# A change to a kernel

A Trainium2 kernel in raw Bass. Each change is traced through the code before it is run; then its result is given, and at the end why.

## The inputs

The reference program's inputs, by name, type and shape:

~~~text
x: float32 [16, 100, 256]
ctx_768: float32 [16, 361, 192]
mask_BxS2_bk0: bool [16, 361]
g_xattn: float32 [4]
g_ffn: float32 [4]
L0_xattn_ln_x_g: float32 [192]
L0_xattn_ln_x_b: float32 [192]
L0_xattn_ln_l_g: float32 [256]
L0_xattn_ln_l_b: float32 [256]
L0_xattn_qn_g: float32 [64]
L0_xattn_kn_g: float32 [64]
L0_xattn_Wq: float32 [256, 256]
L0_xattn_Wkv: float32 [512, 192]
L0_xattn_Wlkv: float32 [512, 256]
L0_xattn_Wo: float32 [256, 256]
L0_xattn_bo: float32 [256]
L0_ffn_router_w: float32 [256, 8]
L0_ffn_router_b: float32 [8]
L0_ffn_w1: float32 [8, 256, 2048]
L0_ffn_b1: float32 [8, 2048]
L0_ffn_w2: float32 [8, 1024, 256]
L0_ffn_b2: float32 [8, 256]
L1_xattn_Wq: float32 [256, 512]
L1_xattn_Wk: float32 [192, 512]
L1_xattn_Wv: float32 [192, 512]
L1_xattn_Wo: float32 [512, 256]
L1_xattn_bo: float32 [256]
L1_ffn_Ws1: float32 [256, 128]
L1_ffn_Ws2: float32 [128, 256]
L1_ffn_W1: float32 [8, 256, 128]
L1_ffn_W2: float32 [8, 128, 256]
L1_ffn_Wr: float32 [256, 8]
L2_xattn_Wq: float32 [256, 256]
L2_xattn_Wk: float32 [256, 192]
L2_xattn_Wv: float32 [256, 192]
L2_xattn_Wo: float32 [256, 256]
L2_xattn_bo: float32 [256]
L2_ffn_gate_w: float32 [8, 256]
L2_ffn_weight: float32 [8, 256, 256]
L3_xattn_ln1_g: float32 [256]
L3_xattn_ln1_b: float32 [256]
L3_xattn_ln2_g: float32 [192]
L3_xattn_ln2_b: float32 [192]
L3_xattn_Wq: float32 [256, 256]
L3_xattn_bq: float32 [256]
L3_xattn_Wk: float32 [192, 256]
L3_xattn_bk: float32 [256]
L3_xattn_Wv: float32 [192, 256]
L3_xattn_bv: float32 [256]
L3_xattn_Wo: float32 [256, 256]
L3_xattn_bo: float32 [256]
L3_ffn_slot_init: float32 [64, 256]
L3_ffn_w1: float32 [512, 128]
L3_ffn_b1: float32 [128]
L3_ffn_w2: float32 [128, 64]
L3_ffn_b2: float32 [64]
L3_ffn_tau: float32 [1]
L3_ffn_Wih: float32 [768, 256]
L3_ffn_Whh: float32 [768, 256]
L3_ffn_bih: float32 [768]
L3_ffn_bhh: float32 [768]
L3_ffn_wq: float32 [256, 64]
L3_ffn_bq: float32 [64]
L3_ffn_wk: float32 [256, 64]
L3_ffn_bk: float32 [64]
L3_ffn_wv: float32 [256, 256]
L3_ffn_bv: float32 [256]
L3_ffn_ln_g: float32 [256]
L3_ffn_ln_b: float32 [256]
L3_ffn_wvp: float32 [256, 256]
L3_ffn_bvp: float32 [256]
L3_ffn_wo: float32 [256, 256]
L3_ffn_bo: float32 [256]
~~~

## The kernel

This version passes the check below. Parts that the changes do not touch are left out, as marked.

~~~python
from contextlib import ExitStack
import concourse.bass as bass
from concourse import mybir
ALU = mybir.AluOpType
ACT = mybir.ActivationFunctionType
F32 = mybir.dt.float32
U8 = mybir.dt.uint8
U32 = mybir.dt.uint32
I32 = mybir.dt.int32
AXX = mybir.AxisListType.X
B, T, D = 16, 100, 256
NC, DC = 361, 192
P = 128
NCH = 3
LAST = NC - (NCH - 1) * P
NKP = NCH * P
CW = (P, DC - P)
LN_EPS = 1e-5
FAR = -1.0e30
HEADS = (4, 8, 4, 1)
HWID = (64, 64, 64, 256)
# ... lines 22 to 32 stand in the diff
E0, HID0 = 8, 1024
TILES0 = (B * T - E0) // P + E0
STEPS0 = -(-B * T // P)
# ... lines 36 to 41 stand in the diff
class Named:
    def __init__(self, **by_name):
        self.by_name = by_name
    def __getattr__(self, name):
        return self.by_name[name]
def signals(nc, ctx, phase, names):
    return Named(**{n: ctx.enter_context(nc.semaphore(f"{phase}_{n}")) for n in names.split()})
class Signal:
    def __init__(self, sem, before):
        self.sem, self.before = sem, before
# ... lines 52 to 58 stand in the diff
    counts.update(ctx_in0=16 * B, ctx_in1=16 * B, mask_in0=8 * B * (L == 0), mask_in1=8 * B * (L == 0), cleared=1)
    return counts
def wait_for(eng, signal, count):
    if isinstance(count, int) and count <= 0:
        return
    eng.wait_ge(signal.sem, signal.before + count)
def apart(eng):
    eng.nop(nofuse=True)
def wait_count(eng, sem, count):
    if isinstance(count, int) and count <= 0:
        return
    eng.wait_ge(sem, count)
def pipelined(eng, prepare, attend, finish, n=B):
    prepare(0, 0)
    attend(0, 0, True)
    attend(1, 1, True)
    with eng.Fori(1, n // 2 - 1) as i:
        attend(2 * i, 0, True)
        attend(2 * i + 1, 1, True)
# ... lines 78 to 80 left out
def in_turn(eng, one, n=B):
    one(0, 0)
    one(1, 1)
    with eng.Fori(1, n // 2) as i:
        one(2 * i, 0)
        one(2 * i + 1, 1)
def flamingo_kernel(nc, a, out, last_phase=99):
    ctx = ExitStack()
    with ctx:
# ... lines 90 to 93 left out
        X = sb("X", [P, B, D])
        ident = sb("ident", [P, P])
        gates = sb("gates", [P, 8])
        neg_half = sb("neg_half", [P, 32])
# ... lines 98 to 130 left out
        def row(phase, name):
            n = a[name].shape[0]
            w = sb(name, [P, n])
            loads.append((phase, w[:, :], a[name].rearrange("(o n) -> o n", o=1).broadcast_to([P, n])))
# ... lines 135 to 166 left out
        start = signals(nc, ctx, "start", "x_loaded consts gates gates_done neg_half scaled zeros")
# ... lines 168 to 175 left out
        for L in range(4):
            before = {n: sum(raised_by_attention(k)[n] for k in range(L) if 2 * k in BUILT) for n in raised_by_attention(0)}
            at.append(Named(**{n: Signal(sem, before[n]) for n, sem in shared.by_name.items()}))
        mx0 = signals(nc, ctx, "routed", "ln_x rstd_x x_turned x_copied logits route "
                      "xr_copied ranks places zeroed scattered rows_in0 rows_in1 w1_in0 w1_in1 w2_in0 w2_in1 rows_turned rows_copied value gate sigmoid hidden out "
                      "y_copied y_stored0 y_stored1 gathered resid")
        mx1 = signals(nc, ctx, "squared", "ln_x rstd_x x_turned x_copied logits route exped ones hidden relu squared masked "
                      "h_turned h_copied out resid")
        mx2 = signals(nc, ctx, "linear", "ln_x rstd_x x_turned x_copied logits route exped out combined resid")
        mx3 = signals(nc, ctx, "slots", "w_in consts const_sums ln_x rstd_x x_turned x_copied hidden gelu logits picked "
# ... lines 186 to 196 left out
        QK = [area.take(5, D) for _ in range(2)]
        QKsq = area.take(5, D)
# ... lines 199 to 211 left out
        ss = [area.take(20) for _ in range(2)]
        rr = [area.take(20) for _ in range(2)]
# ... lines 214 to 290 left out
        for dst, n in ((Sbih, "bih"), (Sbhh, "bhh"), (Sb2, "b2"), (Sbv, "bv"), (Sbvp, "bvp"), (Sbo, "bo"), (TAU[:, 0:1], "tau")):
            src = a["F3_" + n]
            slot_loads.append((dst, src.rearrange("(o n) -> o n", o=1).broadcast_to([P, src.shape[0]])))
# ... lines 294 to 309 left out
        def _(sp):
            sp.dma_start(X[0:T, :, :], a["x"].rearrange("b t d -> t b d")).then_inc(start.x_loaded, 16)
            sp.dma_start(ident[:, :], a["ident"]).then_inc(start.consts, 16)
            sp.dma_start(gates[:, :], a["gates"].rearrange("(o n) -> o n", o=1).broadcast_to([P, 8])).then_inc(start.gates, 16)
# ... lines 314 to 317 left out
            sp.dma_start(sorted_x.rearrange("(i p) d -> p i d", p=P),
                         zeros[:, :].rearrange("p (o d) -> p o d", o=1).broadcast_to([P, TILES0, D])).then_inc(mx0.zeroed, 16)
# ... lines 320 to 323 left out
            def attention(L):
# ... lines 325 to 328 left out
                def load(t, j):
                    bt = bass.ds(t, 1)
                    if L in (0, 3):
                        wait_for(sp, s.ln_ctx, 10 * (t - 1))
# ... lines 333 to 340 left out
                        if L == 0:
                            wait_for(sp, s.mask_row, t - 1)
                            apart(sp)
                            sp.dma_start(M8[j][0:T, :], a["mask"][bt, :].broadcast_to([T, NC])
                                         ).then_inc((s.mask_in0, s.mask_in1)[j].sem, 16)
                    else:
                        wait_for(sp, s.proj, STEPS[L] * (t - 1))
# ... lines 348 to 357 left out
                with sp.Fori(1, B // 2) as i:
                    load(2 * i, 0)
                    load(2 * i + 1, 1)
            def routed_experts():
# ... lines 362 to 366 left out
                def load(i, j):
# ... lines 368 to 376 left out
                    if isinstance(i, int) and i == 0:
# ... lines 378 to 383 left out
                    sp.dma_start(B2[j][:, :], a["F0_b2"][one, :].broadcast_to([P, D])).then_inc((s.w2_in0, s.w2_in1)[j], 16)
# ... lines 385 to 391 left out
                with sp.Fori(1, TILES0 // 2) as i:
# ... lines 393 to 410 left out
                    sp.dma_start(dst, src).then_inc(mx3.w_in, 16)
            for p in phases:
                if p % 2 == 0:
                    attention(p // 2)
                else:
                    (routed_experts, squared_experts, linear_experts, slot_mixer)[p // 2]()
            begin(sp, None)
            for p in range(8):
                if n_loads[p]:
                    sp.wait_ge(loaded[p], 16 * n_loads[p])
            sp.dma_start(out.rearrange("b t d -> t b d"), X[0:T, :, :]).then_inc(stored, 16)
            sp.wait_ge(stored, 16)
        @block.gpsimd
        def _(pool):
            nc.gpsimd.memset(zeros[:, :], 0.0).then_inc(start.zeros, 1)
            nc.gpsimd.memset(ones[:, :], 1.0).then_inc(start.zeros, 1)
            nc.gpsimd.memset(neg_half[:, :], -0.5).then_inc(start.neg_half, 1)
            pool.wait_ge(start.neg_half, 1)
            def attention(L):
                s = at[L]
                begin(pool, 2 * L)
                def prepare(t, j):
                    def ln_ctx():
                        wait_for(pool, s.ln_ctx, 10 * t + 7)
                        nc.gpsimd.tensor_tensor(rs[j][:, 0:3], rs[j][:, 0:3], neg_half[:, 0:3], ALU.pow
                                                ).then_inc(s.rstd_ctx.sem, 1)
                    def ln_x(k):
                        wait_for(pool, s.ln_x, 4 * (NORMS[L] * t + k) + 3)
                        nc.gpsimd.tensor_tensor(rs[j][0:T, 3:4], rs[j][0:T, 3:4], neg_half[0:T, 0:1], ALU.pow
                                                ).then_inc(s.rstd_x.sem, 1)
                    if L in (0, 3):
                        ln_ctx()
# ... lines 443 to 451 stand in the diff
                begin(pool, p)
                pool.wait_ge(s.ln_x, 2 * B + 1)
                nc.gpsimd.tensor_tensor(Frs[0:T, :], Frs[0:T, :], neg_half[0:T, 0:B], ALU.pow).then_inc(s.rstd_x, 1)
                if last:
                    end(pool)
            def routed_experts():
                s = mx0
                rstd_x(s, 1, last=False)
                pool.wait_ge(s.places, PLACED)
                pool.wait_ge(s.zeroed, 16)
                for t in range(B):
                    nc.gpsimd.indirect_dma_start(sorted_x, bass.IndirectOffsetOnAxis(PI[0:T, t:t + 1], 0), XR0[0:T, t, :],
                                                 None).then_inc(s.scattered, 16)
                pool.wait_ge(s.scattered, 16 * B)
                pool.wait_ge(s.y_stored0, 8 * TILES0)
                pool.wait_ge(s.y_stored1, 8 * TILES0)
                for t in range(B):
                    nc.gpsimd.indirect_dma_start(XR0[0:T, t, :], None, sorted_y,
                                                 bass.IndirectOffsetOnAxis(PI[0:T, t:t + 1], 0)).then_inc(s.gathered, 16)
# ... lines 471 to 475 left out
            def slot_mixer():
                s = mx3
                rstd_x(s, 7, last=False)
                def one(u, k):
                    pool.wait_ge(s.y_stats, 4 * (u + 1))
                    nc.gpsimd.tensor_tensor(pair[k].yrs[:, :], pair[k].yrs[:, :], neg_half[:, 0:1], ALU.pow
                                            ).then_inc(s.rstd_y, 1)
                with pool.Fori(0, B // 4) as i:
# ... lines 484 to 492 left out
        def _(act):
# ... lines 494 to 498 left out
            def attention(L):
                s = at[L]
                H, W, NK = HEADS[L], HWID[L], KEYS[L]
                scale = float(W) ** -0.5
# ... lines 503 to 508 left out
                def step(t, j, n):
                    src = J_bank[(j * STEPS[L] + n) % 2]
                    wait_for(act, s.proj, STEPS[L] * t + n + 1)
                    kind = n
                    if L == 0:
# ... lines 514 to 521 left out
                        elif n in (3, 4, 5, 6):
                            nc.scalar.copy(QK[j][:, n - 3, :], src[:, 0:D])
                            ins = nc.scalar.copy(vv(0, j)[:, n - 3, :], src[:, D:2 * D])
                        elif n == 7:
                            ins = nc.scalar.copy(QK[j][0:T, 4, :], src[0:T, 0:D])
# ... lines 527 to 564 left out
                    ins.then_inc(s.copied.sem, 1)
                def exp(t, j, h):
                    n = H * t + h
                    k = (H * j + h) % 2
# ... lines 569 to 579 left out
                def prepare(t, j):
                    for n in range(STEPS[L]):
                        step(t, j, n)
                def attend(t, j, more):
                    exp(t, j, 0)
                    if H > 1:
                        exp(t, j, 1)
                    if not (isinstance(t, int) and t == 0):
                        o_copy(t - 1, 1 - j)
                    for h in range(H):
                        if more:
                            for n in GROUPS[L][h]:
                                step(t + 1, 1 - j, n)
                        if h + 2 < H:
                            exp(t, j, h + 2)
                pipelined(act, prepare, attend, o_copy)
# ... lines 596 to 603 left out
            def routed_experts():
# ... lines 605 to 607 left out
                in_turn(act, lambda t, j: x_copy(s, t, j))
# ... lines 609 to 612 left out
                def tile(i, j, more):
# ... lines 614 to 619 left out
                    if more:
# ... lines 621 to 623 left out
            def squared_experts():
# ... lines 625 to 631 left out
                def prepare(t, j):
                    x_copy(s, t, j)
                    exp_difference(s, 9, t, j)
                    for g in range(3):
                        hidden(t, j, g)
                def attend(t, j, more):
                    if more:
                        prepare(t + 1, 1 - j)
                pipelined(act, prepare, attend, lambda t, j: None)
                end(act)
            def linear_experts():
                s = mx2
                begin(act, 5)
                def prepare(t, j):
                    x_copy(s, t, j)
                    exp_difference(s, 11, t, j)
                in_turn(act, prepare)
                end(act)
            def slot_mixer():
# ... lines 651 to 653 left out
                def prepare(t, j):
                    x_copy(s, t, j)
                def attend(t, j, more):
                    act.wait_ge(s.hidden, t + 1)
                    if isinstance(t, int) and t == 0:
                        act.wait_ge(s.consts, 9)
                    nc.scalar.activation(HG[j][:, :], bank[1 + j][:, 0:T], ACT.Gelu, bias=Sb1[:, 0:1]).then_inc(s.gelu, 1)
                    if more:
                        prepare(t + 1, 1 - j)
                pipelined(act, prepare, attend, lambda t, j: None)
# ... lines 664 to 706 left out
                with act.Fori(0, B // 4) as i:
# ... lines 708 to 717 left out
        def _(dve):
            dve.wait_ge(start.gates_done, 1)
            dve.wait_ge(start.x_loaded, 16)
            def attention(L):
                s = at[L]
                H, W, NK, CH = HEADS[L], HWID[L], KEYS[L], CHUNKS[L]
                begin(dve, 2 * L)
                for j in range(2):
                    if L in (0, 3):
                        nc.vector.memset(C[j][96:P, NCH - 1, :], 0.0)
                    if L == 0:
                        nc.vector.memset(XT[j][:, :, T:P], 0.0)
                        nc.vector.memset(QK[j][96:P, 4, :], 1.0)
# ... lines 731 to 740 left out
                def ln_ctx_stats(t, j):
                    wait_for(dve, (s.ctx_in0, s.ctx_in1)[j], 32 * (t // 2 + 1))
                    b = 10 * t
                    for c in range(NCH):
                        nc.vector.bn_stats(st6[j][:, c, :], C[j][:, c, :]).then_inc(s.ln_ctx.sem, 1)
                    wait_for(dve, s.ln_ctx, b + 3)
                    apart(dve)
                    for c in range(NCH):
                        nc.vector.bn_aggr(mv[j][:, c, :], st6[j][:, c, :]).then_inc(s.ln_ctx.sem, 1)
                    wait_for(dve, s.ln_ctx, b + 6)
                    nc.vector.tensor_scalar(rs[j][:, 0:3], mv[j][:, 0:3, 1], LN_EPS, None, ALU.add).then_inc(s.ln_ctx.sem, 1)
                def ln_ctx_norm(t, j):
                    wait_for(dve, s.rstd_ctx, t + 1)
                    for c in range(NCH):
                        nc.vector.tensor_scalar(CNorm[j][:, c, :], C[j][:, c, :], mv[j][:, c, 0:1], rs[j][:, c:c + 1],
                                                ALU.subtract, ALU.mult).then_inc(s.ln_ctx.sem, 1)
                def ln_x(t, j, k):
                    b = 4 * (NORMS[L] * t + k)
                    src = X[0:T, bass.ds(t, 1), :] if k == 0 else XN[j][0:T, :]
                    dst = XN[j] if k == 0 else XN2[j]
                    if k:
                        wait_for(dve, s.ln_x, b)
                    nc.vector.bn_stats(st6[j][0:T, 3, :], src).then_inc(s.ln_x.sem, 1)
                    wait_for(dve, s.ln_x, b + 1)
                    apart(dve)
                    nc.vector.bn_aggr(mv[j][0:T, 3, :], st6[j][0:T, 3, :]).then_inc(s.ln_x.sem, 1)
                    wait_for(dve, s.ln_x, b + 2)
                    nc.vector.tensor_scalar(rs[j][0:T, 3:4], mv[j][0:T, 3, 1:2], LN_EPS, None, ALU.add).then_inc(s.ln_x.sem, 1)
                def ln_x_norm(t, j, k):
                    src = X[0:T, bass.ds(t, 1), :] if k == 0 else XN[j][0:T, :]
                    dst = XN[j] if k == 0 else XN2[j]
                    wait_for(dve, s.rstd_x, NORMS[L] * t + k + 1)
                    nc.vector.tensor_scalar(dst[0:T, :], src, mv[j][0:T, 3, 0:1], rs[j][0:T, 3:4],
                                            ALU.subtract, ALU.mult).then_inc(s.ln_x.sem, 1)
                def mask_row(t, j):
                    wait_for(dve, (s.mask_in0, s.mask_in1)[j], 16 * (t // 2 + 1))
# ... lines 777 to 797 stand in the diff
                    wait_for(dve, s.scores, n + 1)
                    if L == 0:
                        if h == 0:
                            wait_for(dve, s.mask_row, t + 1)
                        sc = S_bank[k][0:T, 0:NK]
                        apart(dve)
                        nc.vector.tensor_tensor_reduce(out=sc, in0=sc, in1=MR[j][0:T, :, :].rearrange("p c n -> p (c n)"),
                                                       scale=1.0, scalar=-3.0e38, op0=ALU.add, op1=ALU.max,
                                                       accum_out=pmax[k][0:T, :]).then_inc(s.maxed.sem, 1)
                        wait_for(dve, s.maxed, 2 * n + 1)
                        nc.vector.tensor_scalar(nmax[k][0:T, :], pmax[k][0:T, :], -1.0, None, ALU.mult).then_inc(s.maxed.sem, 1)
                    else:
                        nc.vector.tensor_reduce(nmax[k][0:T, :], S_bank[k][0:T, 0:NK], axis=AXX, op=ALU.max,
                                                negate=True).then_inc(s.maxed.sem, 1)
                def probs_copy(t, j, h):
                    n = H * t + h
                    k = (H * j + h) % 2
                    wait_for(dve, s.probs_turned, n + 1)
                    wait_for(dve, s.pv, n - 1)
                    nc.vector.tensor_copy(PT[k][:, 0:CH, :], PT_bank[k][:, 0:CH * T].rearrange("p (c t) -> p c t", c=CH)
                                          ).then_inc(s.probs_copied.sem, 1)
                def o_scale(t, j):
                    wait_for(dve, s.pv, H * (t + 1))
                    wait_for(dve, s.o_turned, t)
                    nc.vector.reciprocal(rinv[0:T, 0:H], rsum[j][0:T, 0:H]).then_inc(s.o_scaled.sem, 1)
                    wait_for(dve, s.o_scaled, 2 * t + 1)
                    if H == 1:
                        nc.vector.scalar_tensor_tensor(O[0:T, 0:W], O_bank[0:T, 0:W], rinv[0:T, 0:1], bv3[0:T, :],
                                                       ALU.mult, ALU.add).then_inc(s.o_scaled.sem, 1)
                    else:
                        nc.vector.tensor_tensor(O[0:T, 0:H * W].rearrange("p (h w) -> p h w", h=H),
                                                O_bank[0:T, 0:H * W].rearrange("p (h w) -> p h w", h=H),
                                                rinv[0:T, 0:H].rearrange("p (h o) -> p h o", o=1).broadcast_to([T, H, W]),
                                                ALU.mult).then_inc(s.o_scaled.sem, 1)
                def residual(t, j):
                    wait_for(dve, s.out, t + 1)
                    nc.vector.tensor_tensor(RO[0:T, :], R_bank[0:T, 0:D], bo[L][0:T, :], ALU.add).then_inc(s.resid.sem, 1)
                    wait_for(dve, s.resid, 2 * t + 1)
                    xt = X[0:T, bass.ds(t, 1), :].rearrange("p o d -> p (o d)")
                    nc.vector.scalar_tensor_tensor(xt, RO[0:T, :], gates[0:T, L:L + 1], xt, ALU.mult, ALU.add
                                                   ).then_inc(s.resid.sem, 1)
                def norms(t, j):
                    if L in (0, 3):
                        ln_ctx_stats(t, j)
# ... lines 842 to 874 stand in the diff
            def x_stats(s):
                for t in range(B):
                    nc.vector.bn_stats(Fst6[0:T, t, :], X[0:T, t, :]).then_inc(s.ln_x, 1)
                dve.wait_ge(s.ln_x, B)
                for t in range(B):
                    nc.vector.bn_aggr(Fmv[0:T, t, :], Fst6[0:T, t, :]).then_inc(s.ln_x, 1)
                dve.wait_ge(s.ln_x, 2 * B)
                nc.vector.tensor_scalar(Frs[0:T, :], Fmv[0:T, :, 1], LN_EPS, None, ALU.add).then_inc(s.ln_x, 1)
                dve.wait_ge(s.rstd_x, 1)
            def x_norm(s, t, j):
                wait_count(dve, s.x_turned, t - 1)
                nc.vector.tensor_scalar(FX[j][0:T, :], X[0:T, bass.ds(t, 1), :].rearrange("p o d -> p (o d)"),
                                        Fmv[0:T, bass.ds(t, 1), 0:1].rearrange("p o n -> p (o n)"),
                                        Frs[0:T, bass.ds(t, 1)], ALU.subtract, ALU.mult).then_inc(s.ln_x, 1)
            def choose(s, n, t, j, bias=None):
                b = n * t
                dve.wait_ge(s.logits, t + 1)
                if bias is None:
# ... lines 893 to 910 left out
            def routed_experts():
# ... lines 912 to 915 left out
                def prepare(t, j):
                    x_norm(s, t, j)
                    dve.wait_ge(s.ln_x, 2 * B + 1 + t + 1)
                    nc.vector.tensor_copy(XR0[0:T, bass.ds(t, 1), :].rearrange("p o d -> p (o d)"), FX[j][0:T, :]
                                          ).then_inc(s.xr_copied, 1)
                def attend(t, j, more):
                    if more:
                        prepare(t + 1, 1 - j)
# ... lines 924 to 926 left out
                pipelined(dve, prepare, attend, lambda t, j: None)
# ... lines 928 to 936 left out
                nc.vector.tensor_tensor(OH[0:T, :, :], iota[0:T, :].rearrange("p (o e) -> p o e", o=1).broadcast_to([T, B, E0]),
                                        I1[0:T, :].rearrange("p (b o) -> p b o", o=1).broadcast_to([T, B, E0]),
                                        ALU.is_equal).then_inc(s.route, 1)
                def wide(v, dims):
                    return v.broadcast_to([P, *dims])
# ... lines 942 to 957 left out
                nc.vector.reduce_sum(NT[0][:, :], GT[:, :, :], axis=AXX).then_inc(s.places, 1)
# ... lines 959 to 973 left out
                nc.vector.reduce_sum(TX[0][:, :], TE[:, :, :], axis=AXX).then_inc(s.places, 1)
                nc.vector.tensor_scalar(NT[2][:, :], NT[1][:, :], float(P), None, ALU.mult).then_inc(s.places, 1)
# ... lines 976 to 979 left out
                nc.vector.tensor_tensor(PLACE[0:T, :, :], PLACE[0:T, :, :],
                                        NT[2][0:T, :].rearrange("p (o e) -> p o e", o=1).broadcast_to([T, B, E0]),
# ... lines 982 to 984 left out
                nc.vector.tensor_tensor(PLACE[0:T, :, :], PLACE[0:T, :, :], OH[0:T, :, :], ALU.mult).then_inc(s.places, 1)
                dve.wait_ge(s.places, 27)
                nc.vector.reduce_sum(PF[0:T, :], PLACE[0:T, :, :], axis=AXX).then_inc(s.places, 1)
# ... lines 988 to 990 left out
                def tile(i, j):
                    for f in range(HID0 // P):
# ... lines 993 to 997 left out
                        nc.vector.scalar_tensor_tensor(AC[:, f, :], bank[4 + f % 2][:, 0:P], B1[j][:, f:f + 1],
                                                       SG[f % 2][:, :], ALU.add, ALU.mult).then_inc(s.hidden, 1)
# ... lines 1000 to 1002 left out
                in_turn(dve, tile, TILES0)
                dve.wait_ge(s.gathered, 16 * B)
                nc.vector.scalar_tensor_tensor(X[0:T, :, :], XR0[0:T, :, :], gates[0:T, 4:5], X[0:T, :, :], ALU.mult, ALU.add
                                               ).then_inc(s.resid, 1)
                end(dve)
            def squared_experts():
# ... lines 1009 to 1016 left out
                def route(t, j):
# ... lines 1018 to 1021 left out
                    nc.vector.tensor_scalar(WF[j][0:T, 1:9], iota[0:T, :], IF[j][0:T, 0:1], ED[j][0:T, 4:5],
                                            ALU.is_equal, ALU.mult).then_inc(s.route, 1)
                    dve.wait_ge(s.route, 9 * t + 9)
                def mask(t, j, g):
                    dve.wait_ge(s.squared, 3 * t + g + 1)
                    v = SQ[g][0:T, :].rearrange("p (e n) -> p e n", e=3)
                    w = WF[j][0:T, 3 * g:3 * g + 3].rearrange("p (e o) -> p e o", o=1).broadcast_to([T, 3, HID1])
                    nc.vector.tensor_tensor(v, v, w, ALU.mult).then_inc(s.masked, 1)
# ... lines 1030 to 1033 left out
                def residual(t, j):
                    dve.wait_ge(s.out, t + 1)
                    xt = X[0:T, bass.ds(t, 1), :].rearrange("p o d -> p (o d)")
                    nc.vector.scalar_tensor_tensor(xt, bank[7][0:T, 0:D], gates[0:T, 5:6], xt, ALU.mult, ALU.add
                                                   ).then_inc(s.resid, 1)
                def prepare(t, j):
                    x_norm(s, t, j)
                    route(t, j)
                    for g in range(3):
                        mask(t, j, g)
                def attend(t, j, more):
                    if more:
# ... lines 1046 to 1048 left out
                    if more:
# ... lines 1050 to 1052 left out
                    if more:
                        mask(t + 1, 1 - j, 1)
                        mask(t + 1, 1 - j, 2)
                pipelined(dve, prepare, attend, lambda t, j: None)
                end(dve)
            def linear_experts():
# ... lines 1059 to 1063 left out
                def route(t, j):
                    choose(s, 11, t, j)
                    first_weight(s, 11, t, j)
                    nc.vector.tensor_tensor(ED[j][0:T, 4:5], ED[j][0:T, 1:2], ED[j][0:T, 3:4], ALU.mult).then_inc(s.route, 1)
                    nc.vector.tensor_scalar(WF[j][0:T, 0:8], iota[0:T, :], IF[j][0:T, 0:1], ED[j][0:T, 3:4],
                                            ALU.is_equal, ALU.mult).then_inc(s.route, 1)
                    dve.wait_ge(s.route, 11 * t + 8)
                    nc.vector.tensor_scalar(WB[j][0:T, :], iota[0:T, :], IF[j][0:T, 1:2], ED[j][0:T, 4:5],
                                            ALU.is_equal, ALU.mult).then_inc(s.route, 1)
# ... lines 1073 to 1075 left out
                def combine(t, j, g):
                    dve.wait_ge(s.out, 4 * t + g + 1)
                    for k in range(2):
                        e = 2 * g + k
                        y, w = bank[2 + g][0:T, k * D:(k + 1) * D], WF[j][0:T, e:e + 1]
                        if e == 0:
                            nc.vector.tensor_scalar(ACC[0:T, :], y, w, None, ALU.mult).then_inc(s.combined, 1)
                        else:
                            dve.wait_ge(s.combined, 8 * t + e)
                            nc.vector.scalar_tensor_tensor(ACC[0:T, :], y, w, ACC[0:T, :], ALU.mult, ALU.add
                                                           ).then_inc(s.combined, 1)
                def prepare(t, j):
                    x_norm(s, t, j)
                    route(t, j)
                def attend(t, j, more):
                    if more:
# ... lines 1092 to 1096 left out
                    nc.vector.scalar_tensor_tensor(xt, ACC[0:T, :], gates[0:T, 6:7], xt, ALU.mult, ALU.add
                                                   ).then_inc(s.resid, 1)
                    if more:
                        route(t + 1, 1 - j)
                pipelined(dve, prepare, attend, lambda t, j: None)
                end(dve)
            def slot_mixer():
# ... lines 1104 to 1111 left out
                nc.vector.reduce_sum(MEAN[:, :, :].rearrange("p c o -> p (c o)"), SIT[:, :, 0:NS], axis=AXX
                                     ).then_inc(s.consts, 1)
                nc.vector.tensor_scalar(TAU[:, 1:2], TAU[:, 0:1], -1.0, None, ALU.mult).then_inc(s.consts, 1)
                dve.wait_ge(s.consts, 3)
                nc.vector.tensor_scalar(MEAN[:, :, :], MEAN[:, :, :], 1.0 / NS, None, ALU.mult).then_inc(s.consts, 1)
# ... lines 1117 to 1128 left out
                def pick(t, j):
                    b = 8 * t
                    dve.wait_ge(s.ln_x, 2 * B + 1 + t + 1)
# ... lines 1132 to 1136 left out
                    nc.vector.tensor_scalar(LS[j][0:T, :], LS[j][0:T, :], TAU[0:T, 0:1], None, ALU.mult
# ... lines 1138 to 1151 left out
                    nc.vector.scalar_tensor_tensor(ML[0:T, bass.ds(t, 1), :].rearrange("p o n -> p (o n)"), LR[j][0:T, :],
                                                   FAR, LS[j][0:T, :], ALU.mult, ALU.add).then_inc(s.picked, 1)
                def prepare(t, j):
                    x_norm(s, t, j)
                def attend(t, j, more):
                    if more:
                        prepare(t + 1, 1 - j)
                    pick(t, j)
                pipelined(dve, prepare, attend, lambda t, j: None)
                def alpha(u, k):
# ... lines 1162 to 1165 left out
                    for m in range(2):
                        nc.vector.tensor_scalar(w.ALP[0:T, m, m * NS:(m + 1) * NS], w.AL[0:T, m, :], w.AR[0:T, m:m + 1],
                                                None, ALU.mult).then_inc(s.alpha, 1)
                def pooled(u, k):
# ... lines 1170 to 1175 left out
                    nc.vector.tensor_scalar(w.SU[:, :], bank[4 * k][:, 0:D], w.DEN[:, 0:1], None, ALU.mult
# ... lines 1177 to 1185 left out
                def rz_done(u, k):
                    w = pair[k]
                    dve.wait_ge(s.rz_tanh, u + 1)
                    nc.vector.tensor_scalar(w.RZ[:, :], w.RZ[:, :], 0.5, 0.5, ALU.mult, ALU.add).then_inc(s.rz_done, 1)
                    dve.wait_ge(s.rz_done, 3 * u + 1)
                    nc.vector.tensor_tensor(w.RZ[:, 0:D], w.RZ[:, 0:D], GH[:, 512:768], ALU.mult).then_inc(s.rz_done, 1)
                    dve.wait_ge(s.rz_done, 3 * u + 2)
                    nc.vector.tensor_tensor(w.NN[:, :], w.NN[:, :], w.RZ[:, 0:D], ALU.add).then_inc(s.rz_done, 1)
                def slots_new(u, k):
# ... lines 1195 to 1198 left out
                    nc.vector.tensor_tensor(w.S[:, :], w.S[:, :], w.RZ[:, D:2 * D], ALU.mult).then_inc(s.slots_new, 1)
# ... lines 1200 to 1205 left out
                def masked(u, k):
                    w = pair[k]
                    dve.wait_ge(s.attn, u + 1)
                    nc.vector.scalar_tensor_tensor(w.AT[:, :], bank[4 * k + 2][:, 0:P], float(DQ) ** -0.5, BD[:, :],
                                                   ALU.mult, ALU.add).then_inc(s.masked, 1)
                    dve.wait_ge(s.masked, 2 * u + 1)
                    nc.vector.tensor_reduce(w.AX[:, :], w.AT[:, :], axis=AXX, op=ALU.max, negate=True).then_inc(s.masked, 1)
# ... lines 1213 to 1217 left out
                def y_stats(u, k):
# ... lines 1219 to 1221 left out
                    nc.vector.scalar_tensor_tensor(w.Y[:, :], bank[4 * k + 2][:, 0:D], w.AI[:, 0:1], w.S[:, :],
                                                   ALU.mult, ALU.add).then_inc(s.y_stats, 1)
# ... lines 1224 to 1230 left out
                def y_norm(u, k):
                    w = pair[k]
                    dve.wait_ge(s.rstd_y, u + 1)
                    nc.vector.tensor_scalar(w.Y[:, :], w.Y[:, :], w.ymv[:, 0:1], w.yrs[:, :], ALU.subtract, ALU.mult
# ... lines 1235 to 1239 left out
                def residual(u, k):
                    dve.wait_ge(s.out, u + 1)
                    r = pair[k].RZ[0:T, :].rearrange("p (m d) -> p m d", m=2)
                    nc.vector.tensor_tensor(r, bank[4 * k + 2][0:T, :].rearrange("p (m d) -> p m d", m=2),
                                            Sbo[0:T, :].rearrange("p (o d) -> p o d", o=1).broadcast_to([T, 2, D]), ALU.add
# ... lines 1245 to 1247 left out
                    nc.vector.scalar_tensor_tensor(xt, r, gates[0:T, 7:8], xt, ALU.mult, ALU.add).then_inc(s.resid, 1)
                with dve.Fori(0, B // 4) as i:
# ... lines 1250 to 1260 left out
        def _(pe):
            pe.wait_ge(start.consts, 16)
            def attention(L):
                s = at[L]
                H, W, NK, CH = HEADS[L], HWID[L], KEYS[L], CHUNKS[L]
# ... lines 1266 to 1270 left out
                def step(t, j, n):
                    dst = J_bank[(j * STEPS[L] + n) % 2]
                    wait_for(pe, s.copied, STEPS[L] * t + n - 1)
                    done = STEPS[L] * t
                    mm, tr = nc.tensor.matmul, nc.tensor.transpose
                    def ctx_turn(c):
                        if c == 0:
                            wait_for(pe, s.ln_ctx, 10 * (t + 1))
# ... lines 1279 to 1283 left out
                    def x_turn():
                        wait_for(pe, s.ln_x, 4 * NORMS[L] * (t + 1))
                        src = XN2[j] if NORMS[L] == 2 else XN[j]
                        for c in range(2):
                            ins = tr(dst[:, c * T:(c + 1) * T], src[0:T, c * P:(c + 1) * P], ident[0:T, 0:T])
                        return ins
                    def rows(lhs, parts, w, n_out, m_out):
                        for c in range(2):
                            ins = mm(dst[0:m_out, 0:n_out], lhs(c), w[0:parts[c], c, 0:n_out], start=(c == 0), stop=(c == 1))
                        return ins
                    if L == 0:
                        if n in (0, 1):
                            ins = ctx_turn(n)
                        elif n == 2:
                            ins = x_turn()
                        elif n in (3, 4, 5):
                            wait_for(pe, s.copied, done + 2)
                            k = n - 3
                            ins = rows(lambda c: CT[j][0:CW[c], c, k * P:(k + 1) * P], CW, wkv0, 512, P)
                        elif n == 6:
                            wait_for(pe, s.copied, done + 3)
                            ins = rows(lambda c: XT[j][:, c, :], (P, P), wlkv0, 512, P)
                        elif n == 7:
# ... lines 1307 to 1313 stand in the diff
                            for m in range(2):
                                ins = tr(dst[:, m * T:(m + 1) * T], QK[j][0:T, 4, m * P:(m + 1) * P], ident[0:T, 0:T])
                    else:
                        kind = n
                        if L == 3:
                            kind = n - 2
                            if n in (0, 1):
                                ins = ctx_turn(n)
                        first = done + (3 if L == 3 else 1)
                        if kind == 0:
                            ins = x_turn()
                        elif kind == 1:
                            wait_for(pe, s.copied, first)
                            for m in range(MQ):
                                for c in range(2):
                                    ins = mm(dst[:, m * T:(m + 1) * T], wq[L][:, c, m * P:(m + 1) * P], XT[j][:, c, 0:T],
                                             start=(c == 0), stop=(c == 1))
                        elif 2 <= kind < 2 + MQ:
                            m = kind - 2
# ... lines 1333 to 1340 left out
                    ins.then_inc(s.proj.sem, 1)
                def scores(t, j, h):
                    n = H * t + h
                    k = (H * j + h) % 2
                    wait_for(pe, s.exped, n - 1)
                    if h == 0:
                        wait_for(pe, s.copied, STEPS[L] * (t + 1))
                    if H == 1:
# ... lines 1349 to 1351 left out
                    else:
                        m, b = h // 2, W * (h % 2)
                        ins = nc.tensor.matmul(S_bank[k][0:T, 0:NK], QT[j][b:b + W, m, :], kt(L, j)[b:b + W, m, 0:NK],
                                               start=True, stop=True)
                    ins.then_inc(s.scores.sem, 1)
                def probs_turn(t, j, h):
                    n = H * t + h
                    k = (H * j + h) % 2
                    wait_for(pe, s.exped, n + 1)
                    wait_for(pe, s.probs_copied, n - 1)
                    for c in range(CH):
                        ins = nc.tensor.transpose(PT_bank[k][:, c * T:(c + 1) * T], PR[k][0:T, c, :], ident[0:T, 0:T])
                    ins.then_inc(s.probs_turned.sem, 1)
                def weigh(t, j, h):
                    n = H * t + h
                    k = (H * j + h) % 2
# ... lines 1368 to 1370 left out
                    for c in range(CH):
                        ins = nc.tensor.matmul(O_bank[0:T, h * W:(h + 1) * W], PT[k][:, c, :],
                                               vv(L, j)[:, c, h * W:(h + 1) * W], start=(c == 0), stop=(c == CH - 1))
                    ins.then_inc(s.pv.sem, 1)
                def o_turn(t, j):
                    wait_for(pe, s.o_scaled, 2 * (t + 1))
                    wait_for(pe, s.resid, 2 * t)
                    for m in range(H * W // P):
                        ins = nc.tensor.transpose(R_bank[:, m * T:(m + 1) * T], O[0:T, m * P:(m + 1) * P], ident[0:T, 0:T])
                    ins.then_inc(s.o_turned.sem, 1)
                def project(t, j):
                    wait_for(pe, s.o_copied, t + 1)
                    M = H * W // P
                    for m in range(M):
                        ins = nc.tensor.matmul(R_bank[0:T, 0:D], OT[:, m, :], wo[L][:, m, :], start=(m == 0), stop=(m == M - 1))
                    ins.then_inc(s.out.sem, 1)
                def prepare(t, j):
                    for n in range(STEPS[L]):
                        step(t, j, n)
                def attend(t, j, more):
                    started = not (isinstance(t, int) and t == 0)
                    scores(t, j, 0)
                    if H > 1:
                        scores(t, j, 1)
# ... lines 1395 to 1408 stand in the diff
                    project(t, j)
                pipelined(pe, prepare, attend, finish)
                end(pe)
            def x_turn(s, t, j):
                pe.wait_ge(s.ln_x, 2 * B + 1 + t + 1)
                wait_count(pe, s.x_copied, t)
                for c in range(2):
                    ins = nc.tensor.transpose(bank[0][:, c * T:(c + 1) * T], FX[j][0:T, c * P:(c + 1) * P], ident[0:T, 0:T])
                ins.then_inc(s.x_turned, 1)
            def logits(s, w, n_route, t, j):
                pe.wait_ge(s.x_copied, t + 1)
                wait_count(pe, s.route, n_route * (t - 1) + 1)
                for c in range(2):
                    ins = nc.tensor.matmul(bank[1][0:T, 0:8], FXT[j][:, c, :], w[:, c, :], start=(c == 0), stop=(c == 1))
                ins.then_inc(s.logits, 1)
            def routed_experts():
                s = mx0
                begin(pe, 1)
                pe.wait_ge(loaded[1], 16 * n_loads[1])
                def attend(t, j, more):
                    pe.wait_ge(s.x_copied, t + 1)
                    if more:
# ... lines 1431 to 1445 left out
                def tile(i, j, more):
# ... lines 1447 to 1457 left out
                    if more:
# ... lines 1459 to 1468 left out
            def squared_experts():
# ... lines 1470 to 1494 left out
                def prepare(t, j):
                    x_turn(s, t, j)
                    logits(s, ew1, 9, t, j)
                    for g in range(3):
                        hidden(t, j, g)
                def attend(t, j, more):
# ... lines 1501 to 1503 left out
                    if more:
# ... lines 1505 to 1507 left out
                    if more:
# ... lines 1509 to 1511 left out
                    if more:
                        hidden(t + 1, 1 - j, 1)
                        hidden(t + 1, 1 - j, 2)
                pipelined(pe, prepare, attend, lambda t, j: None)
                end(pe)
            def linear_experts():
# ... lines 1518 to 1527 left out
                def prepare(t, j):
                    x_turn(s, t, j)
                    logits(s, ew2, 11, t, j)
                def attend(t, j, more):
                    for g in range(4):
                        experts(t, j, g)
                        if g == 1 and more:
                            x_turn(s, t + 1, 1 - j)
                    if more:
                        logits(s, ew2, 11, t + 1, 1 - j)
                pipelined(pe, prepare, attend, lambda t, j: None)
                end(pe)
            def slot_mixer():
# ... lines 1541 to 1552 left out
                def prepare(t, j):
                    x_turn(s, t, j)
                def attend(t, j, more):
# ... lines 1556 to 1560 left out
                    if more:
                        prepare(t + 1, 1 - j)
# ... lines 1563 to 1565 left out
                pipelined(pe, prepare, attend, lambda t, j: None)
# ... lines 1567 to 1634 left out
                with pe.Fori(0, B // 4) as i:
# ... lines 1636 to 1681 left out
    for L in range(4):
# ... lines 1683 to 1704 left out
~~~

## The check

Each version is built for the chip and then run in the instruction-level simulator with its race detector on. The run must end, and the outputs must be finite and agree with the reference within bounds. A version can fail by a data race, a semaphore race, a deadlock, NaN or inf, wrong values, a read of memory that it has not written, or a refusal by the build. The simulator fills memory that was never written with NaN and refuses most reads of bytes that still belong to an earlier tile.

## Change 1, to the kernel above

~~~diff
--- before.py
+++ after.py
@@ -22,11 +22,12 @@
 KEYS = (NKP + P, NC, NC, NC)
 CHUNKS = (NCH + 1, NCH, NCH, NCH)
 GROUPS = (
-    ((0, 1, 2), (3, 4, 5), (6, 7), (8, 9, 10)),
+    ((0, 1, 2, 3), (4, 5, 6), (7,), (8, 9, 10)),
     ((0,), (1, 2), (3,), (4,), (5,), (6,), (7,), (8,)),
     ((0, 1), (2, 3), (4, 5), (6,)),
     ((0, 1, 2, 3, 4, 5, 6, 7, 8),),
 )
+EARLY = 2
 STEPS = tuple(sum(len(g) for g in gs) for gs in GROUPS)
 NORMS = (2, 1, 1, 2)
 MAXES = (2, 1, 1, 1)
@@ -36,6 +37,7 @@
 E1, HID1 = 8, 128
 E2 = 8
 NS, TOPS, DQ = 64, 8, 64
+SQUARES_AT, SCALED_AT = (0, 3, 6, 11, 15), (9, 10, 14, 18, 19)
 BUILT = (0, 1, 2, 3, 4, 5, 6, 7)
 PLACED = 29
 WORK = 24600
@@ -52,7 +54,7 @@
 def raised_by_attention(L):
     H, own_ctx = HEADS[L], L in (0, 3)
     per_batch = {"ln_ctx": 10 * own_ctx, "rstd_ctx": own_ctx, "ln_x": 4 * NORMS[L], "rstd_x": NORMS[L],
-                 "proj": STEPS[L], "copied": STEPS[L], "mask_row": L == 0, "qk_rms": 4 * (L == 0), "rqk": L == 0,
+                 "proj": STEPS[L], "copied": STEPS[L], "mask_row": L == 0, "qk_rms": 4 * 5 * (L == 0), "rqk": 5 * (L == 0),
                  "scores": H, "maxed": MAXES[L] * H, "exped": H, "probs_turned": H, "probs_copied": H, "pv": H,
                  "o_scaled": 2, "o_turned": 1, "o_copied": 1, "out": 1, "resid": 2}
     counts = {n: B * int(c) for n, c in per_batch.items()}
@@ -443,9 +445,10 @@
                     for k in range(NORMS[L]):
                         ln_x(k)
                     if L == 0:
-                        wait_for(pool, s.qk_rms, 4 * t + 3)
-                        nc.gpsimd.tensor_tensor(rr[j][:, :], rr[j][:, :], neg_half[:, 0:20], ALU.pow
-                                                ).then_inc(s.rqk.sem, 1)
+                        for k in range(5):
+                            wait_for(pool, s.qk_rms, 20 * t + SQUARES_AT[k] + 3)
+                            nc.gpsimd.tensor_tensor(rr[j][:, 4 * k:4 * k + 4], rr[j][:, 4 * k:4 * k + 4], neg_half[:, 0:4],
+                                                    ALU.pow).then_inc(s.rqk.sem, 1)
                 in_turn(pool, prepare)
                 end(pool)
             def rstd_x(s, p, last=True):
@@ -777,21 +780,22 @@
                     mr = MR[j][0:T, :, :].rearrange("p c n -> p (c n)")
                     nc.vector.tensor_scalar(mr[:, 0:NC], M8[j][0:T, :], -FAR, FAR, ALU.mult, ALU.add
                                             ).then_inc(s.mask_row.sem, 1)
-                def rms(t, j):
-                    wait_for(dve, s.copied, STEPS[L] * t + 8)
-                    b = 4 * t
-                    nc.vector.tensor_tensor(QKsq[:, :, :], QK[j][:, :, :], QK[j][:, :, :], ALU.mult).then_inc(s.qk_rms.sem, 1)
+                def rms(t, j, k):
+                    wait_for(dve, s.copied, STEPS[L] * t + 4 + k)
+                    b = 20 * t + SQUARES_AT[k]
+                    cols = slice(4 * k, 4 * k + 4)
+                    nc.vector.tensor_tensor(QKsq[:, k, :], QK[j][:, k, :], QK[j][:, k, :], ALU.mult).then_inc(s.qk_rms.sem, 1)
                     wait_for(dve, s.qk_rms, b + 1)
-                    nc.vector.reduce_sum(ss[j][:, :], QKsq[:, :, :].rearrange("p c (h w) -> p (c h) w", w=W), axis=AXX
+                    nc.vector.reduce_sum(ss[j][:, cols], QKsq[:, k, :].rearrange("p (h w) -> p h w", w=W), axis=AXX
                                          ).then_inc(s.qk_rms.sem, 1)
                     wait_for(dve, s.qk_rms, b + 2)
-                    nc.vector.tensor_scalar(rr[j][:, :], ss[j][:, :], 1.0 / W, 1e-16, ALU.mult, ALU.max
+                    nc.vector.tensor_scalar(rr[j][:, cols], ss[j][:, cols], 1.0 / W, 1e-16, ALU.mult, ALU.max
                                             ).then_inc(s.qk_rms.sem, 1)
-                def rms_scale(t, j):
-                    wait_for(dve, s.rqk, t + 1)
-                    v = QK[j][:, :, :].rearrange("p c (h w) -> p (c h) w", w=W)
-                    nc.vector.tensor_tensor(v, v, rr[j][:, :].rearrange("p (n o) -> p n o", o=1).broadcast_to([P, 20, W]),
-                                            ALU.mult).then_inc(s.qk_rms.sem, 1)
+                def rms_scale(t, j, k):
+                    wait_for(dve, s.rqk, 5 * t + k + 1)
+                    v = QK[j][:, k, :].rearrange("p (h w) -> p h w", w=W)
+                    r = rr[j][:, 4 * k:4 * k + 4].rearrange("p (n o) -> p n o", o=1).broadcast_to([P, 4, W])
+                    nc.vector.tensor_tensor(v, v, r, ALU.mult).then_inc(s.qk_rms.sem, 1)
                 def maximum(t, j, h):
                     n = H * t + h
                     k = (H * j + h) % 2
@@ -842,33 +846,50 @@
                     ln_x(t, j, 0)
                     if L in (0, 3):
                         ln_ctx_norm(t, j)
-                    if L == 0:
-                        mask_row(t, j)
                     ln_x_norm(t, j, 0)
                     if NORMS[L] == 2:
                         ln_x(t, j, 1)
                         ln_x_norm(t, j, 1)
+                def rms_1(t, j):
+                    rms(t, j, 0)
+                def rms_2(t, j):
+                    rms(t, j, 1)
+                    rms(t, j, 2)
+                    rms_scale(t, j, 0)
+                    rms_scale(t, j, 1)
+                def rms_3(t, j):
+                    rms(t, j, 3)
+                    rms_scale(t, j, 2)
+                def rms_4(t, j):
+                    rms(t, j, 4)
+                    rms_scale(t, j, 3)
+                    rms_scale(t, j, 4)
+                rms_parts = (rms_1, rms_2, rms_3, rms_4)
                 def prepare(t, j):
-                    norms(t, j)
+                    norms(0, 0)
+                    norms(1, 1)
                     if L == 0:
-                        rms(t, j)
-                        rms_scale(t, j)
+                        mask_row(0, 0)
+                        mask_row(1, 1)
+                        for part in rms_parts:
+                            part(0, 0)
                 def attend(t, j, more):
+                    two_more = more and not (isinstance(t, int) and t == B - 2)
                     maximum(t, j, 0)
                     if H > 1:
                         maximum(t, j, 1)
-                    if more:
-                        norms(t + 1, 1 - j)
+                    if two_more:
+                        norms(t + 2, j)
                     for h in range(H):
                         probs_copy(t, j, h)
                         if h == 0 and not (isinstance(t, int) and t == 0):
                             residual(t - 1, 1 - j)
                         if h + 2 < H:
                             maximum(t, j, h + 2)
-                        if L == 0 and more and h == 2:
-                            rms(t + 1, 1 - j)
-                    if L == 0 and more:
-                        rms_scale(t + 1, 1 - j)
+                        if L == 0 and more:
+                            rms_parts[h](t + 1, 1 - j)
+                    if L == 0 and two_more:
+                        mask_row(t + 2, j)
                     o_scale(t, j)
                 pipelined(dve, prepare, attend, residual)
                 end(dve)
@@ -1307,7 +1328,7 @@
                             ins = rows(lambda c: XT[j][:, c, 0:T], (P, P), wq[0], D, T)
                         elif n in (8, 9):
                             m = n - 8
-                            wait_for(pe, s.qk_rms, 4 * (t + 1))
+                            wait_for(pe, s.qk_rms, 20 * (t + 1))
                             for k in range(4):
                                 ins = tr(dst[:, k * P:(k + 1) * P], QK[j][:, k, m * P:(m + 1) * P], ident[:, :])
                         else:
@@ -1395,14 +1416,21 @@
                     if started:
                         o_turn(t - 1, 1 - j)
                     for h in range(H):
-                        probs_turn(t, j, h)
+                        if H == 1 and more:
+                            for n in range(EARLY):
+                                step(t + 1, 1 - j, n)
+                        if H > 1:
+                            probs_turn(t, j, h)
                         if h + 2 < H:
                             scores(t, j, h + 2)
                         if h == 0 and started:
                             project(t - 1, 1 - j)
+                        if H == 1:
+                            probs_turn(t, j, h)
                         if more:
                             for n in GROUPS[L][h]:
-                                step(t + 1, 1 - j, n)
+                                if H > 1 or n >= EARLY:
+                                    step(t + 1, 1 - j, n)
                         weigh(t, j, h)
                 def finish(t, j):
                     o_turn(t, j)
~~~

### Trace

1. The diff, hunk by hunk.
 - `GROUPS[0]` regroups the 11 projection steps; `EARLY = 2` is new.
 - `SQUARES_AT`, `SCALED_AT` are new constants.
 - `raised_by_attention`: `qk_rms` goes to 20 per batch and `rqk` to 5, for L=0.
 - Pool `prepare`: one `pow` becomes five on slices of `rr[j]`, each behind a `qk_rms` wait.
 - DVE `rms`/`rms_scale`: split by slice k over `QK`, `QKsq`, `ss`, `rr`.
 - DVE `prepare`/`attend`: norms run two batches ahead (`C`, `CNorm`, `XN`, `XN2`, `rs`, `mv`, `st6`), `mask_row` moves, and the rms parts spread over heads.
 - PE step 8/9 waits for `20 * (t + 1)`.
 - PE `attend`: for H=1, two steps move ahead of `probs_turn`.

2. Step grouping. L=0 has 4+3+1+3 = 11 steps in the order 0 to 10, so `STEPS[0]` stays 11. The ACT loop walks the same `GROUPS[L][h]`, so copies keep the order of the projections.

3. Do the `qk_rms` numbers match the DVE's order? For one batch: rms 0 gives 1–3, rms 1 gives 4–6, rms 2 gives 7–9, scales 0 and 1 give 10 and 11, rms 3 gives 12–14, scale 2 gives 15, rms 4 gives 16–18, scales 3 and 4 give 19 and 20. The bases before each rms are 0, 3, 6, 11, 15, equal to `SQUARES_AT`. The total of 20 matches `raised_by_attention` and the PE wait. `SCALED_AT` (9, 10, 14, 18, 19) agrees as well, though no printed line uses it. The numbering is consistent.

4. Do the slices see their data? `rms(t, j, k)` waits for `copied` at `STEPS[L] * t + 4 + k`. ACT copies `QK[j][:, n - 3, :]` at step n = 3 + k, which is the copy numbered 4 + k, and `QK[j][0:T, 4, :]` at n = 7, numbered 8. Each slice is therefore written before it is squared. The rows of slice 4 from 96 up come from the memset of 1.0. The new `pow` has 4 columns of `rr` and 4 of `neg_half`, all SBUF, legal on Pool.

5. Do norms two batches ahead overwrite something still needed? `norms(t + 2, j)` writes `CNorm[j]` and `XN2[j]`, which the turns of batch t read. It follows `maximum(t, j, 0)`, which waits for `scores` at n + 1. PE issues those scores only after `wait_for(pe, s.copied, STEPS[L] * (t + 1))`, so every turn of batch t has been read and copied. The overwrite is ordered. For SP, `load(t + 2, j)` waits `ln_ctx` at 10*(t+1), reached when norms of batch t end, and the mask load waits on `mask_row` of batch t, which the DVE does ahead of that point. The loads can keep up.

6. Does Pool serve the DVE in the order in which the DVE now asks? Pool's `in_turn(pool, prepare)` runs `one(0, 0)`, then `one(1, 1)`. For L=0, `one(0, 0)` is: `ln_ctx()` for batch 0, `ln_x(0)`, `ln_x(1)`, then five times `wait_for(pool, s.qk_rms, 20 * t + SQUARES_AT[k] + 3)` with a `pow`. Only then does batch 1's `ln_ctx()` come.
 The DVE's `prepare` is now `norms(0, 0)`, `norms(1, 1)`, `mask_row(0, 0)`, `mask_row(1, 1)`, then the rms parts of batch 0.

7. First trip by hand, with `before` = 0 for L=0. DVE `norms(0, 0)`: `ln_ctx` reaches 7; Pool's wait for 7 passes and `rstd_ctx` becomes 1; `ln_ctx_norm(0)` needs 1 and takes `ln_ctx` to 10. Both x norms work likewise: `ln_x` 3 releases Pool, `rstd_x` 1; then `ln_x` 7 releases Pool, `rstd_x` 2. Pool has now finished its `ln_x(1)` and reaches the wait `qk_rms` >= 0 + 0 + 3 = 3.
 DVE goes on to `norms(1, 1)`: `ln_ctx_stats` takes `ln_ctx` to 17, `ln_x(1, 1, 0)` takes `ln_x` to 11, and `ln_ctx_norm(1, 1)` waits `rstd_ctx` >= t + 1 = 2.
 The second `rstd_ctx` increment comes from Pool's `ln_ctx` of batch 1, behind the `qk_rms` wait. The first three `qk_rms` increments come from the DVE's `rms(0, 0, 0)`, behind `norms(1, 1)` in the DVE's program.

8. Can anything break this circle? Question one: is there another source of `qk_rms`? The printed lines raise it only in `rms` and `rms_scale`, both DVE. Question two: is there another source of `rstd_ctx`? Only Pool's `ln_ctx`. Question three: may an engine pass a wait? Each engine has its own instruction stream and sits at a `wait_ge` in that stream; the Trainium skill's architecture page says engines synchronize only through semaphores, and its TensorE page calls the Vector queue strict FIFO. Question four: is the wait skipped because its count is not positive? The counts are 3 and 2, so both are emitted. The circle stays: Pool holds at 3 with `qk_rms` 0, DVE holds at 2 with `rstd_ctx` 1.

9. A middle trip shows the same pattern. In `attend(t)` the DVE issues `norms(t + 2, j)` before `rms_parts[h](t + 1, 1 - j)`, while Pool places `rqk` of t + 1 before `ln_ctx` of t + 2. The last trips, without `two_more`, are never reached.

10. H=1 in PE (L=3): steps 0 and 1 of the next batch wait on `copied` 9(t+1)-1 and 9(t+1), and on `ln_ctx` of batch t + 1, which DVE did one trip earlier. ACT runs `exp`, `o_copy`, then the steps, and `o_turn` precedes them on PE, so no circle forms here. Norms for L=1 to 3 meet no `rqk` on Pool, so the fault is confined to L=0.

11. Weighing. Counts, slices and buffer reuse hold. The order between Pool's `rqk` of batch 0 and the DVE's norms of batch 1 is certain to block on every schedule, in the first attention phase, before an output is written. No race was found in what executes ahead of it. The expected result is a run that never ends.

Verdict before the run: it deadlocks (chance of passing: 3 in 100).

### Result

The version deadlocked.

~~~text
DeadlockException: Deadlock detected!
simulate(): machine quiescent with 42 timeline(s) still parked — deadlock:
  core 0 I-1020: parked on SemWait { wait: SyncWait { sync_type: semaphore, id: 121, ant_name: Some("attn_proj"), wait_mode: sem_ge_imm, wait_value: Some(9), wait_reg: None }, receive_overhead_ns: 8 }
  core 0 I-144: parked on SemWait { wait: SyncWait { sync_type: semaphore, id: 123, ant_name: Some("attn_mask_row"), wait_mode: sem_ge_reg, wait_value: None, wait_reg: Some("SP_tmp_127") }, receive_overhead_ns: 0 }
  core 0 I-2858: parked on SemWait { wait: SyncWait { sync_type: semaphore, id: 118, ant_name: Some("attn_rstd_ctx"), wait_mode: sem_ge_imm, wait_value: Some(2), wait_reg: None }, receive_overhead_ns: 7 }
[cut]
~~~

## Trying a fix

Steps 6 to 8 found it: `attn_rstd_ctx` 2 is the DVE in `ln_ctx_norm(1, 1)`, `attn_proj` 9 is ACT's step 8, and `attn_mask_row` is SP's mask load. The message is cut before Pool's line. Pool must serve norms one batch ahead of its `rqk` powers, matching the DVE.

~~~diff
--- before.py
+++ after.py
@@ -445,10 +445,21 @@
                     for k in range(NORMS[L]):
                         ln_x(k)
-                    if L == 0:
-                        for k in range(5):
-                            wait_for(pool, s.qk_rms, 20 * t + SQUARES_AT[k] + 3)
-                            nc.gpsimd.tensor_tensor(rr[j][:, 4 * k:4 * k + 4], rr[j][:, 4 * k:4 * k + 4], neg_half[:, 0:4],
-                                                    ALU.pow).then_inc(s.rqk.sem, 1)
-                in_turn(pool, prepare)
+                def rqk(t, j):
+                    for k in range(5):
+                        wait_for(pool, s.qk_rms, 20 * t + SQUARES_AT[k] + 3)
+                        nc.gpsimd.tensor_tensor(rr[j][:, 4 * k:4 * k + 4], rr[j][:, 4 * k:4 * k + 4], neg_half[:, 0:4],
+                                                ALU.pow).then_inc(s.rqk.sem, 1)
+                if L == 0:
+                    prepare(0, 0)
+                    prepare(1, 1)
+                    rqk(0, 0)
+                    with pool.Fori(0, B // 2 - 1) as i:
+                        prepare(2 * i + 2, 0)
+                        rqk(2 * i + 1, 1)
+                        prepare(2 * i + 3, 1)
+                        rqk(2 * i + 2, 0)
+                    rqk(B - 1, 1)
+                else:
+                    in_turn(pool, prepare)
                 end(pool)
             def rstd_x(s, p, last=True):
~~~

Pool now runs norms 0 and 1, `rqk` 0, then norms t + 2 before `rqk` t + 1, as the DVE asks. Its seven loop trips cover norms 2 to 15 and `rqk` 1 to 14; the last call covers 15. Totals per signal stay unchanged. The remaining risks are a race or circle hidden by the early stop, perhaps in left-out lines or in the reordered L=3 steps, but the printed waits look sound. Chance of passing: 85 in 100.

The patched version passed the check.

The run confirms that Pool's new order clears the deadlock, with layer 0 and the other layers ending with values in bounds; the patched version was not run on a chip. The patch cures the fault and keeps every part of the change. It adds no wait: it reorders Pool's in-order stream for layer 0 alone, and the other layers keep `in_turn(pool, prepare)`.

## Why change 1 failed

The deciding rule comes from the code: two in-order streams never move again when each waits for an increment that only the other makes, and makes only behind its own wait. Before the change the vector engine finished `rms` and `rms_scale` of a batch before the norms of the next, which was also Pool's order. A chip would hang too; the Trainium skill's page on debugging hangs lists unsatisfiable semaphore waits as a cause.

The trace in hindsight. The forecast before the first run was right. Steps 6 and 7 decided it by laying Pool's order beside the vector engine's and running batches 0 and 1 by hand; both hold. Step 4 is false in one place: with `T` = 100 the copy to `QK[j][0:T, 4, :]` writes rows 96 to 99 of slice 4, so only the rows from 100 up keep what the memset put there. Step 5 is wrong if its "ahead of that point" means the end of the norms of batch t: the changed code runs `mask_row` of a batch after its norms, and the message shows SP parked at `attn_mask_row`, since `mask_row(0, 0)` stands behind `norms(1, 1)`. That wait follows from the circle and is not part of it. The Pool wait for 3 is not among the printed message lines, so that half rests on the code.

The patched version leaves the vector and tensor engine code as the change made it. Its pass therefore also bears out, in the check, the numbering of step 3, the two-ahead reuse of step 5 and the early steps of step 10. Step 9's later circle was never reached in the failing run, since the first trip blocks; the patched loop orders those trips as well.

To carry over. When one engine's work is moved ahead by a batch, write the order of its waits and increments beside the order of each engine that answers it, and run the first two batches: matching counts do not help if the two orders leave each engine waiting for an increment that stands behind the other's wait.
